# A change to a kernel

A Trainium2 kernel in raw Bass. Each change is traced through the code before it is run; then its result is given, and at the end why.

## The inputs

From the reference program:

~~~python
kernel_name = 'mk_sandwich_d1_jaxref_r8_a41854'
_drawn_inputs = setup_inputs
def setup_inputs(seed: int=0):
    np.random.seed(seed)
    _w = jnp.asarray
    def _L0_attn_setup():
        import jax, jax.numpy as jnp
        import numpy as np
        from jax import lax
        D_MODEL = 128
        STATE_DIM = 64
        BATCH = 4
        SEQ_LEN = 1024
        def _cayley_eigenvalues(a_params, n):
            half = n // 2
            a_full = jnp.zeros((n,), dtype=a_params.dtype)
            a_full = a_full.at[1:half + 1].set(a_params)
            a_full = a_full.at[half + 1:].set(-a_params[::-1][:n - half - 1])
            a_hat = jnp.fft.fft(a_full)
            omega = jnp.imag(a_hat)
            ones = jnp.ones_like(omega)
            num = lax.complex(ones, -omega)
            den = lax.complex(ones, omega)
            return num / den
        key = jax.random.key(seed)
        k1, k2, k3, k4 = jax.random.split(key, 4)
        u = jax.random.normal(k1, (BATCH, SEQ_LEN, D_MODEL), dtype=jnp.float32)
        a_params = jax.random.normal(k2, (STATE_DIM // 2,), dtype=jnp.float32) * 0.1
        B_w = jax.random.normal(k3, (STATE_DIM, D_MODEL), dtype=jnp.float32) / np.sqrt(D_MODEL)
        C_w = jax.random.normal(k4, (D_MODEL, STATE_DIM), dtype=jnp.float32) / np.sqrt(STATE_DIM)
        D = jnp.ones((D_MODEL,), dtype=jnp.float32)
        return {'u': u, 'a_params': a_params, 'B_w': B_w, 'C_w': C_w, 'D': D}
    _L0_attn_in = _L0_attn_setup()
    def _L0_ffn_setup():
        import jax, jax.numpy as jnp
        import numpy as np
        B, S, H = (2, 128, 128)
        E, F = (8, 512)
        GATE_TEMP = 0.1
        key = jax.random.key(seed)
        ks = jax.random.split(key, 6)
        s_h = 1.0 / np.sqrt(H)
        s_f = 1.0 / np.sqrt(F)
        return {'hidden_states': jax.random.normal(ks[0], (B, S, H), dtype=jnp.float32), 'w_router': jax.random.normal(ks[1], (H, E), dtype=jnp.float32) * s_h, 'w_gating': jax.random.normal(ks[2], (H, E), dtype=jnp.float32) * s_h, 'w_gate': jax.random.normal(ks[3], (E, H, F), dtype=jnp.float32) * s_h, 'w_up': jax.random.normal(ks[4], (E, H, F), dtype=jnp.float32) * s_h, 'w_down': jax.random.normal(ks[5], (E, F, H), dtype=jnp.float32) * s_f}
    _L0_ffn_in = _L0_ffn_setup()
    _d = {'L0_attn_u': _L0_attn_in['u'], 'L0_attn_a_params': _L0_attn_in['a_params'], 'L0_attn_B_w': _L0_attn_in['B_w'], 'L0_attn_C_w': _L0_attn_in['C_w'], 'L0_attn_D': _L0_attn_in['D'], 'L0_ffn_w_router': _L0_ffn_in['w_router'], 'L0_ffn_w_gating': _L0_ffn_in['w_gating'], 'L0_ffn_w_gate': _L0_ffn_in['w_gate'], 'L0_ffn_w_up': _L0_ffn_in['w_up'], 'L0_ffn_w_down': _L0_ffn_in['w_down']}
    _x0 = _d['L0_attn_u']
    _d['L0_attn_u'] = jax.random.normal(jax.random.fold_in(jax.random.key(seed), 1), (16, 512, 128), dtype=_x0.dtype)
    del _x0
    return _d
def setup_inputs(seed=0):
    import zlib
    import numpy as np
    out = dict(_drawn_inputs(seed))
    spreads = {'L0_attn_D': (1.0, 0.2)}
    factors = {}
    for name, (base, spread) in spreads.items():
        noise = np.random.default_rng([zlib.crc32(name.encode()), seed]).standard_normal(out[name].shape)
        drawn = base * np.exp(spread * noise) if base else spread * noise
        out[name] = jnp.asarray(drawn.astype(out[name].dtype))
    for name, factor in factors.items():
        out[name] = (out[name] * factor).astype(out[name].dtype)
    return out
~~~

## The kernel

This version passes the check below. Parts that the changes do not touch are left out, as marked.

~~~python
from contextlib import ExitStack
import numpy as np
import concourse.bass as bass
from concourse import mybir
P = 128
NCHUNK, SEQ, D = 16, 512, 128
NT = SEQ // P
NS = 64
E, F = 8, 512
NB = F // P
UNITS = E * NB
WCOLS = 3 * F
LAG = 4
# ... lines 14 to 20 stand in the diff
Y_AT = {"stats_y": 6, "norm_y": 8, "z_a": 11, "z_b": 12, "residual": 12, "stats_x1": 14, "norm_x1": 15, "scale_x1_a": 18,
        "scale_x1_b": 19, "block_xe": 20, "hi_xe": 25, "lo_xe": 26, "logits": 28, "softmax": 29, "peak": 30, "silus": 31}
FIRST_X_AT = {"scale_x_a": 1, "scale_x_b": 2, "turn_x": 3, "hi_x": 4, "du": 4, "lo_x": 5, "bu": 7, "move_b": 7, "merge": 8, "enter_cos": 9, "enter_sin": 9, "scan": 10,
              "leave": 11, "move_sines": 12, "fold": 12, "hi_w": 13, "lo_w": 13, "c": 15, "y": 16}
FIRST_Y_AT = {"turn_y": 17, "stats_y": 17, "var_y": 18, "rstd_y": 18, "own_residual": 20, "stats_x1": 21, "var_x1": 22,
# ... lines 26 to 32 left out
FIRST_HALF, SECOND_HALF = slice(0, SEQ // 2), slice(SEQ // 2, SEQ)
SECOND_OWN_AT = {"silus": 0, "exps": 1, "products": 2, "weights": 3}
# ... lines 35 to 38 left out
    if b == 1:
        return [(2, LATE_Y_AT), (2, Y_AT), (3, X_AT)]
    return [(c, at) for c, at in ((b + 1, Y_AT), (b + 2, X_AT)) if c < NCHUNK]
LN_EPS = 1e-5
# ... lines 43 to 49 stand in the diff
X1S = 3
POOL_LO = (1, 3)
def on_pool(k):
    return k % 4 in POOL_LO
# ... lines 54 to 59 left out
def build(nc, x_in, proj_in, angles_in, d_in, wgate_in, wup_in, wdown_in, out):
# ... lines 61 to 70 left out
    with ExitStack() as ctx:
        def sb(name, shape, dt=f32):
            return ctx.enter_context(nc.sbuf_tensor(name, shape, dt))
        def ps(name):
            return ctx.enter_context(nc.psum_tensor(name, [P, SEQ], f32))
        def sem(name):
            return ctx.enter_context(nc.semaphore(name))
        ident = sb("ident", [P, P])
# ... lines 79 to 89 left out
        hid = sb("hid", [P, RING, SEQ])
# ... lines 91 to 94 left out
        act_hi, act_lo = sb("act_hi", [P, SEQ], f32r), sb("act_lo", [P, SEQ], f32r)
        x_sb, xn = sb("x_sb", [P, 2, NT, D]), sb("xn", [P, NT, D])
        y_sb = sb("y_sb", [P, SEQ])
        v_sb, sum_sb = sb("v_sb", [P, SEQ]), sb("sum_sb", [P, SEQ])
        x1 = sb("x1", [P, X1S, NT, D])
        o_sb = sb("o_sb", [P, NT, D])
        acc_t, ffn = sb("acc_t", [P, SEQ]), sb("ffn", [P, NT, D])
        trig = sb("trig", [P, SEQ])
        mix_t, feat, y_tok = sb("mix_t", [P, SEQ]), sb("feat", [P, SEQ]), sb("y_tok", [P, NT, D])
# ... lines 104 to 111 stand in the diff
        gmax, gsum = sb("gmax", [P, NT, 2]), sb("gsum", [P, NT, 2])
        pr, psum_, den = sb("pr", [P, NT, E]), sb("psum_", [P, NT]), sb("den", [P, NT])
        minus_mean = sb("minus_mean", [P, NT, 2])
        var_eps2, rstd2, shift2 = sb("var_eps2", [P, NT]), sb("rstd2", [P, NT]), sb("shift2", [P, NT])
        y_shift = sb("y_shift", [P, 2, NT])
        stats, stats3 = stats13[:, 0:NT], stats13[:, NT:]
        mv, mv3 = mv13[:, 0:NT], mv13[:, NT:]
        var_eps, var_eps3 = var_eps13[:, 0:NT], var_eps13[:, NT:]
        rstd, rstd3 = rstd13[:, 0:NT], rstd13[:, NT:]
        shift, shift3 = shift13[:, 0:NT], shift13[:, NT:]
        proj = o_sb[:].rearrange("p j d -> p (j d)")[:, 0:PROJ]
# ... lines 123 to 127 left out
        m_ps = ps("m_ps")
        n_ps = ps("n_ps")
        angle_loaded, small_loaded, out_free = sem("angle_loaded"), sem("small_loaded"), sem("out_free")
        x_loaded = [sem("x_loaded0"), sem("x_loaded1")]
        w_loaded = [[sem(f"w_loaded{s}_{i}") for i in range(PIECES)] for s in range(2)]
        w_hi_done, w_lo_done = sem("w_hi_done"), sem("w_lo_done")
        const_ready = sem("const_ready")
        proj_split, omega_ready, trig_link, trig_ready = sem("proj_split"), sem("omega_ready"), sem("trig_link"), sem("trig_ready")
        cw_stored, cw_spread = sem("cw_stored"), [sem(f"cw_spread{i}") for i in range(4)]
        mix_link, stat_ready, norm_link, fin_stat, fin_norm = sem("mix_link"), sem("stat_ready"), sem("norm_link"), sem("fin_stat"), sem("fin_norm")
        soft_link = sem("soft_link")
        var_ready, rstd_ready = sem("var_ready"), sem("rstd_ready")
        xn_ready, xn_turned = sem("xn_ready"), sem("xn_turned")
        parts_ready, sines_moved = sem("parts_ready"), sem("sines_moved")
        b_moved, bu_merged = sem("b_moved"), sem("bu_merged")
        first_link = sem("first_link")
        act_hi_ready, act_lo_ready, du_ready = sem("act_hi_ready"), sem("act_lo_ready"), sem("du_ready")
        bu_ready, w_ready, mixed_ready, y_ready = sem("bu_ready"), sem("w_ready"), sem("mixed_ready"), sem("y_ready")
        y_turned, shift_ready, z_ready, x1_ready = sem("y_turned"), sem("shift_ready"), sem("z_ready"), sem("x1_ready")
        x1_shift_ready = sem("x1_shift_ready")
        xe_turned, xe_hi_ready, xe_lo_ready = sem("xe_turned"), sem("xe_hi_ready"), sem("xe_lo_ready")
        logits_ready, raw_read, lg_ready, silus_ready = sem("logits_ready"), sem("raw_read"), sem("lg_ready"), sem("silus_ready")
        cw_ready, cw_t_ready, gate_scaled = sem("cw_ready"), sem("cw_t_ready"), sem("gate_scaled")
        x_stat, x_link, x_rstd, x1n_ready = sem("x_stat"), sem("x_link"), sem("x_rstd"), sem("x1n_ready")
        x_blocked, x_stored, xt_loaded = sem("x_blocked"), sem("x_stored"), sem("xt_loaded")
        y_blocked, y_stored, y_loaded = sem("y_blocked"), sem("y_stored"), sem("y_loaded")
# ... lines 154 to 159 stand in the diff
        minus_ready, lo_made, w_lo_act = sem("minus_ready"), sem("lo_made"), sem("w_lo_act")
        g_done, u_done, gate_ready, hid_ready = sem("g_done"), sem("u_done"), sem("gate_ready"), sem("hid_ready")
        hi_ready, lo_dve, lo_pool = sem("hi_ready"), sem("lo_dve"), sem("lo_pool")
        down_done, part_ready, part_added = sem("down_done"), sem("part_ready"), sem("part_added")
        end_link, end_half, end_half_turned, end_pair = sem("end_link"), sem("end_half"), sem("end_half_turned"), sem("end_pair")
        end_down, end_sum, end_centred = sem("end_down"), sem("end_sum"), sem("end_centred")
        fin_link, fin_turned, fin_var, fin_rstd = sem("fin_link"), sem("fin_turned"), sem("fin_var"), sem("fin_rstd")
        fin_stored, fin_loaded = sem("fin_stored"), sem("fin_loaded")
        fin_shift, fin_z, fin_ready = sem("fin_shift"), sem("fin_z"), sem("fin_ready")
# ... lines 169 to 179 left out
        def _(sp):
# ... lines 181 to 184 left out
            def wait_staged(e, i):
                n = PIECES * (e - 2) + i
                if 0 <= n < PE_PIECES:
                    sp.wait_ge(w_lo_act, n + 1)
                elif n >= PE_PIECES:
                    sp.wait_ge(w_lo_done, n + 1 - PE_PIECES)
# ... lines 191 to 268 left out
            sp.dma_start(proj, proj_in).then_inc(small_loaded, 16)
            sp.dma_start(d_col[:], d_in).then_inc(small_loaded, 16)
# ... lines 271 to 309 left out
        def _(pe):
# ... lines 311 to 314 left out
            def turn(dst, src):
                for j in range(NT):
                    last = nc.tensor.transpose(dst[:, j * P:(j + 1) * P], src(j), ident[:])
                return last
            def make_lo(n):
                e, cols = n // PIECES, slice(n % PIECES * F, (n % PIECES + 1) * F)
                dst = lo_home(n)
                pe.wait_ge(w_hi_done, n + 1)
                if n >= 3:
# ... lines 324 to 337 stand in the diff
            def early_c(tiles):
                for j in tiles:
                    last = nc.tensor.matmul(y_home[j][:, 0:P], v_sb[:, j * P:(j + 1) * P], proj[:, P:P + D],
                                            start=False, stop=True)
# ... lines 342 to 344 left out
            def early_turn_xe(dst, tiles):
                for i, j in enumerate(tiles):
# ... lines 347 to 353 left out
            def mix_bu(c):
# ... lines 355 to 361 left out
                nc.tensor.matmul(m_ps[:], proj_lo[:, 0:P], act_lo[:], start=False, stop=True).then_inc(bu_ready, 1)
# ... lines 363 to 368 left out
            def first_turn_x():
                pe.wait_ge(xn_ready, 2)
                pe.wait_ge(raw_read, 1)
                turn(n_ps, lambda j: xn[:, j, :]).then_inc(xn_turned, 1)
            def first_turn_y():
                pe.wait_ge(y_ready, 2)
                turn(n_ps, lambda j: y_sb[:, j * P:(j + 1) * P]).then_inc(y_turned, 1)
            def first_turn_xe():
                pe.wait_ge(x1n_ready, 1)
                turn(n_ps, lambda j: xn[:, j, :]).then_inc(xe_turned, 1)
# ... lines 379 to 386 left out
            def turn_out_last(c, par):
# ... lines 388 to 390 left out
                nc.tensor.transpose(n_ps[:, P:2 * P], acc[:, par, P:2 * P], ident[:]).then_inc(end_half_turned, 1)
                pe.wait_ge(part_added, ADDS * (c + 1))
                nc.tensor.transpose(u_ps[0][:, 0:P], acc[:, par, 2 * P:3 * P], ident[:])
                nc.tensor.transpose(u_ps[0][:, P:2 * P], acc[:, par, 3 * P:], ident[:]).then_inc(fin_turned, 1)
            def wait_piece(e, i):
                n = PIECES * e + i
                if n < PE_PIECES:
                    pe.wait_ge(w_lo_act, n + 1)
                else:
                    pe.wait_ge(w_lo_done, n + 1 - PE_PIECES)
            def gate_up(c, par, k, first):
                e, b, buf = k // NB, k % NB, k % 2
                for dst, off, used, done in ((g_ps[buf], 0, gate_ready, g_done), (u_ps[buf], F, hid_ready, u_done)):
# ... lines 404 to 407 left out
                    cols = slice(off + b * P, off + (b + 1) * P)
                    exact(dst[:], w_hi[:, e, cols], w_lo[:, e, cols], xe_hi[:, par, :],
                          xe_lo[:, par, :]).then_inc(done, 1)
            def down(c, k, first):
# ... lines 412 to 421 left out
                cols = slice(2 * F + b * D, 2 * F + (b + 1) * D)
# ... lines 423 to 425 left out
            def down_last(k, cols):
# ... lines 427 to 439 left out
                wide = slice(2 * F + b * D, 2 * F + (b + 1) * D)
                last = exact((y_ps[1] if head else m_ps)[:, 0:HALF], w_hi[:, E - 1, wide], w_lo[:, E - 1, wide],
                             hid_hi[:, slot(c, k), cols], hid_lo[:, slot(c, k), cols], start=b == 0, stop=b == NB - 1)
                if k == UNITS - 1:
                    last.then_inc(end_down, 1)
            pe.wait_ge(angle_loaded, 16)
# ... lines 446 to 472 stand in the diff
                    if k >= 2:
                        pe.wait_ge(used, k - 1)
                    elif k == 1:
                        pe.wait_ge(y_ready, 1)
                    for i in range(2):
                        b = 2 * (k % 2) + i
                        wide = slice(off + b * P, off + (b + 1) * P)
                        last = exact(dst[:, i * HALF:(i + 1) * HALF], w_hi[:, 0, wide], w_lo[:, 0, wide],
                                     xe_hi[:, 0, cols], xe_lo[:, 0, cols])
                        if k == 1 and off == 0 and i == 0:
                            pe.wait_ge(xn_half, 2)
                            early_turn_xe(m_ps, (2, 3)).then_inc(xe_turned, 1)
                    last.then_inc(done, 1)
            def item_down(k):
# ... lines 487 to 490 left out
                    pe.wait_ge(lo_dve, lo_count(k))
                for i in range(2):
                    b = 2 * (k % 2) + i
                    wide, part = slice(2 * F + b * D, 2 * F + (b + 1) * D), slice(i * HALF, (i + 1) * HALF)
# ... lines 495 to 501 stand in the diff
                for k in range(UNITS):
                    if first and k == 2:
                        pe.wait_ge(router_split, 1)
                        mix_logits(0)
                    if first and k < NB:
                        item_gate_up(k)
# ... lines 508 to 515 stand in the diff
                    elif not first:
                        down(c - 1, k - LAG + UNITS, False)
                    for m, at in stages(c):
                        if k == at.get("bu"):
                            mix_bu(m)
# ... lines 521 to 537 left out
        def _(act):
            def round_piece(e, i):
                act.wait_ge(w_loaded[e % 2][i], 16 * (e // 2 + 1))
                cols = slice(i * F, (i + 1) * F)
                nc.scalar.activation(w_hi[:, e, cols], stage[:, e % 2, cols], ACT.Copy).then_inc(w_hi_done, 1)
            def keep_lo(n):
# ... lines 544 to 558 stand in the diff
                act.wait_ge((xe_half_turned, xe_turned)[h], 1)
                nc.scalar.activation(xe_hi[:, 0, (FIRST_HALF, SECOND_HALF)[h]], (n_ps, m_ps)[h][:, 0:HALF],
                                     ACT.Copy).then_inc((xe_half_hi, xe_hi_ready)[h], 1)
            def mix_scale_x(c, tiles):
                if tiles[0] == 0:
                    act.wait_ge(x_shift, c + 1)
# ... lines 565 to 568 left out
                    if c == 2:
                        act.wait_ge(xn_turned, 2)
# ... lines 571 to 573 left out
                if tiles[-1] == NT - 1:
                    last.then_inc(xn_ready, 1)
            def mix_hi_x(c):
                if c == 1:
                    act.wait_ge(xn_turned, 2)
# ... lines 579 to 582 left out
                nc.scalar.activation(act_hi[:], src[:], ACT.Copy).then_inc(act_hi_ready, 1)
            def mix_du(c):
# ... lines 585 to 589 left out
                nc.scalar.activation(y_sb[:], src[:], ACT.Copy, scale=d_col[:]).then_inc(du_ready, 1)
            def mix_move_b(c):
                act.wait_ge(bu_ready, c + 1)
                nc.scalar.activation(b_small, m_ps[NS:P, :], ACT.Copy).then_inc(b_moved, 1)
            def mix_move_sines(c):
                act.wait_ge(parts_ready, c)
                nc.scalar.activation(w_sin, m_ps[NS:P, :], ACT.Copy).then_inc(sines_moved, 1)
            def mix_hi_w(c):
                act.wait_ge(w_ready, c + 1)
                nc.scalar.activation(act_hi[0:NS, :], v_sb[0:NS, :], ACT.Copy).then_inc(act_hi_ready, 1)
# ... lines 600 to 619 left out
            def mix_hi_xe(c):
# ... lines 621 to 625 left out
                nc.scalar.activation(xe_hi[:, c % 2, :], src[:], ACT.Copy).then_inc(xe_hi_ready, 1)
# ... lines 627 to 644 left out
            def hid_high(c, k, first):
# ... lines 646 to 648 left out
                nc.scalar.activation(hid_hi[:, slot(c, k), :], hid[:, slot(c, k), :], ACT.Copy).then_inc(hi_ready, 1)
            act.wait_ge(const_ready, 4)
            nc.scalar.activation(ang[:, 6:7], ident[:, 0:1], ACT.Silu)
            nc.scalar.activation(minus[:], ident[:], ACT.Copy, scale=-1.0).then_inc(minus_ready, 1)
            act.wait_ge(small_loaded, 32)
            nc.scalar.activation(proj[:, P + D + E:], proj[:, P + D + E:], ACT.Copy, scale=GATE_SHARP).then_inc(gate_scaled, 1)
            nc.scalar.activation(proj_hi[:, 0:NS], proj[:, 0:NS], ACT.Copy)
            nc.scalar.activation(proj_hi[:, P:], proj[:, P:P + D], ACT.Copy)
# ... lines 657 to 684 stand in the diff
                        early_hi_xe(1)
                    silu(c, k, first)
                    if k >= 1:
                        hid_high(c, k - 1, first)
                    elif not first:
                        hid_high(c - 1, UNITS - 1, False)
                    if first and k in LATE_SPLITS:
                        n = PE_PIECES + LATE_SPLITS.index(k)
# ... lines 693 to 732 left out
        def _(dve):
# ... lines 734 to 737 left out
            def mean_var_1(st, m, ve, link, at):
                dve.wait_ge(link, at + 1)
                nc.vector.tensor_tensor(m[:], st[:, :, 1:3], st[:, :, 4:6], ALU.add)
                nc.vector.tensor_tensor(ve[:], st[:, :, 1], st[:, :, 4], ALU.subtract).then_inc(link, 1)
# ... lines 742 to 746 left out
            def mean_var_3(m, ve, link, at):
                dve.wait_ge(link, at + 3)
                return nc.vector.scalar_tensor_tensor(out=ve[:], in0=m[:, :, 1], scalar=LN_EPS, in1=ve[:],
                                                      op0=ALU.add, op1=ALU.add)
# ... lines 751 to 763 left out
            def early_moments(tiles):
                at = marks[0]
                mean_var(stats13[:, tiles], mv13[:, tiles], var_eps13[:, tiles], head_link, at - 1).then_inc(var_ready, 1)
                marks[0] += 2
            def first_var(n):
                mean_var(stats, mv, var_eps, first_link, 3 * (n - 1)).then_inc(var_ready, 1)
            def first_residual():
                dve.wait_ge(rstd_ready, 6)
                shifts(y_shift[:, 1], mv, rstd).then_inc(shift_ready, 1)
# ... lines 773 to 779 left out
            def early_shift_x():
                dve.wait_ge(rstd_ready, 1)
                shifts(shift[:], mv, rstd).then_inc(x_shift, 1)
            def block_x(c):
                dve.wait_ge(xn_ready, c + 1)
# ... lines 785 to 788 left out
                nc.vector.transpose(mix_t[:], xn[:].rearrange("p j d -> p (j d)")).then_inc(x_blocked, 1)
# ... lines 790 to 793 left out
            def block_xe(c):
# ... lines 795 to 798 left out
                nc.vector.transpose(acc_t[:], xn[:].rearrange("p j d -> p (j d)")).then_inc(xe_blocked, 1)
            def mix_lo_x(c):
# ... lines 801 to 804 left out
                nc.vector.tensor_tensor(act_lo[:], src[:], act_hi[:].bitcast(f32), ALU.subtract).then_inc(act_lo_ready, 1)
            def mix_merge(c):
                dve.wait_ge(b_moved, c)
                nc.vector.tensor_tensor(m_ps[0:NS, :], m_ps[0:NS, :], b_small, ALU.add).then_inc(bu_merged, 1)
# ... lines 809 to 813 left out
            def mix_enter_sin(c):
                nc.vector.tensor_tensor(v_sb[NS:P, :], m_ps[0:NS, :], trig[NS:P, :], ALU.mult).then_inc(mix_link, 1)
            def mix_scan(c):
                dve.wait_ge(mix_link, scan_link(c, 1))
                nc.vector.tensor_tensor_scan(sum_sb[:], v_sb[:], v_sb[:], 0.0, ALU.add, ALU.bypass).then_inc(mix_link, 1)
            def mix_leave(c):
                dve.wait_ge(mix_link, scan_link(c, 2))
                nc.vector.tensor_tensor(m_ps[:], sum_sb[:], trig[:], ALU.mult).then_inc(parts_ready, 1)
            def mix_fold(c):
                dve.wait_ge(sines_moved, c)
                nc.vector.tensor_tensor(v_sb[0:NS, :], m_ps[0:NS, :], w_sin, ALU.add).then_inc(w_ready, 1)
            def mix_lo_w(c):
                dve.wait_ge(w_ready, c + 1)
                dve.wait_ge(act_hi_ready, 2 * c)
                nc.vector.tensor_tensor(act_hi[NS:P, :], v_sb[0:NS, :], act_hi[0:NS, :].bitcast(f32),
                                        ALU.subtract).then_inc(act_lo_ready, 1)
            def mix_y(c):
                dve.wait_ge(mixed_ready, c + 1)
                nc.vector.tensor_tensor(y_sb[:], m_ps[:], y_sb[:], ALU.add).then_inc(y_ready, 1)
# ... lines 833 to 842 left out
            def shift_x1(c):
                dve.wait_ge(rstd_ready, 5 + 2 * c)
                shifts(shift[:], mv, rstd).then_inc(x1_shift_ready, 1)
            def mix_lo_xe(c):
                dve.wait_ge(xe_hi_ready, c + 1)
                src = n_ps if c == 1 else feat
                nc.vector.tensor_tensor(xe_lo[:, c % 2, :], src[:], xe_hi[:, c % 2, :].bitcast(f32),
                                        ALU.subtract).then_inc(xe_lo_ready, 1)
# ... lines 851 to 854 left out
            def mix_softmax_in(c):
# ... lines 856 to 861 left out
                nc.vector.tensor_tensor(lg[:].rearrange("p j r e -> p j (r e)"), parts[:, :, 0, :], parts[:, :, 1, :],
                                        ALU.add).then_inc(soft_link, 1)
            def mix_peak(c):
# ... lines 865 to 869 left out
                nc.vector.tensor_tensor(groups(lg), groups(lg), wide(gmax[:].rearrange(pair), E),
                                        ALU.subtract).then_inc(lg_ready, 1)
# ... lines 872 to 887 left out
            def mix_weights(c):
                at = SOFT_LINKS * c + 6
                dve.wait_ge(soft_link, at)
                nc.vector.scalar_tensor_tensor(out=den[:], in0=den[:], scalar=MIX_EPS, in1=psum_[:],
                                               op0=ALU.mult, op1=ALU.add).then_inc(soft_link, 1)
# ... lines 893 to 925 left out
            def hidden(c, k, first):
# ... lines 927 to 934 left out
                nc.vector.tensor_tensor(hid[:, slot(c, k), :], gate[:, k % 2, :], u_ps[k % 2][:], ALU.mult).then_inc(hid_ready, 1)
            def hid_low(c, k, first):
# ... lines 937 to 942 left out
                nc.vector.tensor_tensor(hid_lo[:, slot(c, k), :], hid[:, slot(c, k), :], hid_hi[:, slot(c, k), :].bitcast(f32),
                                        ALU.subtract).then_inc(lo_dve, 1)
            def weigh(c, par, e, first):
                dve.wait_ge(down_done, UNITS * c + NB * (e + 1))
# ... lines 947 to 956 left out
            links = [0]
            def then(ins, *meanwhile):
                links[0] += 1
                ins.then_inc(trig_link, 1)
                for step in meanwhile:
                    step()
                dve.wait_ge(trig_link, links[0])
            w, w2, r, norm = (ang[:, i:i + 1] for i in range(4))
            nc.vector.memset(half[:], -0.5).then_inc(out_free, 16)
            nc.vector.memset(pair_mean[:, :, 0], 0.5)
# ... lines 967 to 1039 stand in the diff
                return nc.vector.tensor_tensor_scan(mix_t[:, cols], v_sb[:, cols], v_sb[:, cols], begin, ALU.add, ALU.bypass)
            def leave(cols):
                return nc.vector.tensor_tensor(v_sb[:, cols], mix_t[:, cols], trig[:, cols], ALU.mult)
            def add_z(j):
                return nc.vector.scalar_tensor_tensor(out=x1[:, 0, j, :], in0=y_home[j][:, 0:P],
                                                      scalar=rstd[:, j:j + 1], in1=x_sb[:, 0, j, :], op0=ALU.mult, op1=ALU.add)
            def keep_shift(tiles):
                return nc.vector.scalar_tensor_tensor(out=y_shift[:, 0, tiles], in0=mv[:, tiles, 0], scalar=-1.0,
                                                      in1=rstd[:, tiles], op0=ALU.mult, op1=ALU.mult)
            def scale_x1(j):
                return nc.vector.tensor_scalar(xn[:, j, :], x1[:, 0, j, :], mv[:, j, 0:1], rstd[:, j:j + 1], ALU.subtract,
                                               ALU.mult)
            def lo_xe(src, cols):
                return nc.vector.tensor_tensor(xe_lo[:, 0, cols], src[:, 0:HALF], xe_hi[:, 0, cols].bitcast(f32),
                                               ALU.subtract)
            dve.wait_ge(trig_half, 1)
# ... lines 1056 to 1069 stand in the diff
            nc.vector.bn_stats(stats[:, 0, :], y_home[0][:, 0:P])
            mark(nc.vector.bn_stats(stats[:, 1, :], y_home[1][:, 0:P]))
            early_moments(slice(0, 2))
            dve.wait_ge(bu_read, 1)
            summed = mark(run_sum(SECOND_HALF, mix_t[:, HALF - 1:HALF]))
            dve.wait_ge(head_link, summed)
            leave(SECOND_HALF).then_inc(w_ready, 1)
# ... lines 1077 to 1097 left out
            keep_shift(slice(2, 4)).then_inc(y_ready, 1)
# ... lines 1099 to 1102 left out
            lo_xe(n_ps, FIRST_HALF).then_inc(xe_half_lo, 1)
# ... lines 1104 to 1106 left out
            def body(c, par, first, last):
                for k in range(UNITS):
                    if first and k == 1:
                        dve.wait_ge(xe_hi_ready, 1)
                        lo_xe(m_ps, SECOND_HALF).then_inc(xe_lo_ready, 1)
# ... lines 1112 to 1116 left out
                    if first and k == 0:
                        dve.wait_ge(rstd_ready, 5)
                        shifts(shift3[:], mv3, rstd3).then_inc(x_shift, 1)
# ... lines 1120 to 1201 left out
            nc.vector.tensor_tensor(acc[:, end, FIRST_HALF], acc[:, end, FIRST_HALF], y_part[:, last_part, FIRST_HALF],
                                    ALU.add).then_inc(end_half, 1)
# ... lines 1204 to 1208 left out
            nc.vector.tensor_tensor(acc[:, end, SECOND_HALF], acc[:, end, SECOND_HALF], y_part[:, last_part, SECOND_HALF],
                                    ALU.add).then_inc(part_added, 1)
# ... lines 1211 to 1213 left out
            for j in range(NT):
                src = (n_ps if j < NT // 2 else u_ps[0])[:, j % 2 * P:(j % 2 + 1) * P]
                nc.vector.tensor_scalar(o_sb[:, j, :], src, mv2[:, j, 0:1], None, ALU.subtract).then_inc(end_centred, 1)
# ... lines 1217 to 1225 left out
        def _(pool):
            def split_piece(e, i):
                pool.wait_ge(w_hi_done, PIECES * e + i + 1)
                cols = slice(i * F, (i + 1) * F)
                nc.gpsimd.tensor_tensor(w_lo[:, e, cols], stage[:, e % 2, cols], w_hi[:, e, cols].bitcast(f32),
                                        ALU.subtract).then_inc(w_lo_done, 1)
            def early_rstd(n, tiles=slice(0, NT)):
                pool.wait_ge(var_ready, n)
                nc.gpsimd.tensor_tensor(rstd13[:, tiles], var_eps13[:, tiles], half[:, tiles], ALU.pow).then_inc(rstd_ready, 1)
            def moments(st, m, ve, link, at):
                nc.gpsimd.tensor_tensor(m[:], st[:, :, 1:3], st[:, :, 4:6], ALU.add)
                nc.gpsimd.tensor_tensor(ve[:], st[:, :, 1], st[:, :, 4], ALU.subtract).then_inc(link, 1)
# ... lines 1238 to 1241 left out
                nc.gpsimd.tensor_scalar(ve[:], ve[:], 0.25, LN_EPS, ALU.mult, ALU.add).then_inc(link, 1)
                pool.wait_ge(link, at + 3)
                nc.gpsimd.tensor_tensor(ve[:], ve[:], m[:, :, 1], ALU.add).then_inc(link, 1)
                pool.wait_ge(link, at + 4)
            def mix_norm_x(c):
# ... lines 1247 to 1250 left out
                nc.gpsimd.tensor_tensor(shift3[:], mv3[:, :, 0], rstd3[:], ALU.mult).then_inc(x_shift, 1)
# ... lines 1252 to 1373 left out
~~~

## The check

Each version is built for the chip and then run in the instruction-level simulator with its race detector on. The run must end, and the outputs must be finite and agree with the reference within bounds. A version can fail by a data race, a semaphore race, a deadlock, NaN or inf, wrong values, a read of memory that it has not written, or a refusal by the build. The simulator fills memory that was never written with NaN and refuses most reads of bytes that still belong to an earlier tile. The race detector takes semaphore waits and drains, with what follows from them, as order. Queue order serves between TensorE's matmuls and transposes, except in the row-tile case below; on another engine it does not order a compute instruction's write after an earlier compute instruction's read, whatever the distance. It also counts as data races, when nothing orders them, two engines on one PSUM bank and 32-partition quadrant, reads included; two matmuls from different row tiles of one tiling mode into one bank and quadrant; and two Pool instructions in which different Q7 cores both read or both write the same 16 partitions, the cores being counted from each operand's start partition. A wait on an engine's compute instruction covers its earlier compute instructions. Most reads of SBUF or PSUM bytes last written under another tensor's name are refused, padding included.

## Change 1, to the kernel above

~~~diff
--- before.py
+++ after.py
@@ -14,7 +14,8 @@
 RING = 5
 GATE_SHARP = 10.0
 PIECES = WCOLS // F
-PE_PIECES = 9
+PE_PIECES = 7
+STEP = 16
 X_AT = {"load_x": 0, "stats_x": 4, "norm_x": 6, "scale_x_a": 9, "scale_x_b": 10, "block_x": 11, "hi_x": 16, "du": 17,
         "lo_x": 17, "bu": 19, "move_b": 19, "merge": 19, "enter_cos": 20, "enter_sin": 21, "scan": 22, "leave": 23,
         "move_sines": 24, "fold": 24, "hi_w": 25, "lo_w": 26, "c": 28, "y": 30, "block_y": 31}
@@ -43,7 +44,7 @@
 MIX_EPS = 1e-9
 HALF = SEQ // 2
 WARM = 7
-LATE_SPLITS = (3, 4, 5, 6, 7, 9, 11, 13, 14, 15, 17, 19, 21, 23, 25)
+LATE_SPLITS = (3, 4, 5, 6, 7, 9, 11, 13, 14, 15, 17, 19, 21, 23, 25, 26, 27)
 SMALL = 32
 PROJ = P + D + 2 * E
 STORED = 16 * (D // SMALL)
@@ -104,8 +105,8 @@
         proj_hi, proj_lo = sb("proj_hi", [P, P + D], f32r), sb("proj_lo", [P, P + D], f32r)
         router = sb("router", [P, 2, 2 * E], f32r)
         ang = sb("ang", [P, 8])
-        low = sb("low", [P, 2, SMALL + 1])
-        high = sb("high", [P, 2, 4])
+        low = sb("low", [P, 3, STEP + 1])
+        high = sb("high", [P, 2])
         stats2, mv13 = sb("stats2", [P, NT, 6]), sb("mv13", [P, 2 * NT, 2])
         var_eps13, rstd13, shift13 = sb("var_eps13", [P, 2 * NT]), sb("rstd13", [P, 2 * NT]), sb("shift13", [P, 2 * NT])
         lg, e_neg, e_pos = (sb(n, [P, NT, 2, E]) for n in ("lg", "e_neg", "e_pos"))
@@ -154,6 +155,7 @@
         xe_blocked, xe_stored, xet_loaded = sem("xe_blocked"), sem("xe_stored"), sem("xet_loaded")
         fin_tile, head_link = sem("fin_tile"), sem("head_link")
         trig_half, w_half, x_copied, diag_ready = sem("trig_half"), sem("w_half"), sem("x_copied"), sem("diag_ready")
+        x_pair = sem("x_pair")
         x_shift, bu_read, y_half_made = sem("x_shift"), sem("bu_read"), sem("y_half_made")
         xn_half, xe_half_turned, xe_half_hi, xe_half_lo = (sem(n) for n in ("xn_half", "xe_half_turned", "xe_half_hi", "xe_half_lo"))
         first_bias, router_split = sem("first_bias"), sem("router_split")
@@ -324,14 +326,14 @@
                     pe.wait_ge(w_lo_act, n - 2)
                 nc.tensor.matmul(dst[:], ident[:], stage[:, e % 2, cols], start=True, stop=False)
                 nc.tensor.matmul(dst[:], minus[:], w_hi[:, e, cols], start=False, stop=True).then_inc(lo_made, 1)
-            def early_turn_x():
-                pe.wait_ge(xn_ready, 1)
-                turn(n_ps, lambda j: xn[:, j, :]).then_inc(xn_turned, 1)
-            def early_bu():
-                pe.wait_ge(small_loaded, 32)
-                pe.wait_ge(trig_link, 1)
-                pe.wait_ge(x_copied, 1)
-                nc.tensor.matmul(m_ps[:], proj[:, 0:P], hid[:, 0, :], start=True, stop=True).then_inc(bu_ready, 1)
+            def early_turn_x(tiles):
+                pe.wait_ge((x_pair, xn_ready)[tiles[0] // 2], 1)
+                for j in tiles:
+                    last = nc.tensor.transpose(n_ps[:, j * P:(j + 1) * P], xn[:, j, :], ident[:])
+                return last
+            def early_bu(cols):
+                pe.wait_ge(x_copied, 1 if cols == FIRST_HALF else 2)
+                return nc.tensor.matmul(m_ps[:, cols], proj[:, 0:P], hid[:, 0, cols], start=True, stop=True)
             def early_skip(tiles):
                 for j in tiles:
                     nc.tensor.matmul(y_home[j][:, 0:P], hid[:, 0, j * P:(j + 1) * P], diag, start=True, stop=False)
@@ -446,27 +448,30 @@
             nc.tensor.matmul(m_ps[:, 0:1], angles[:, 0:P], angles[:, P:], start=True, stop=True).then_inc(omega_ready, 1)
             pe.wait_ge(const_ready, 4)
             keep_warm(WARM)
-            early_turn_x()
             pe.wait_ge(minus_ready, 1)
             make_lo(0)
-            early_bu()
+            early_turn_x((0, 1))
+            early_turn_x((2, 3)).then_inc(xn_turned, 1)
+            pe.wait_ge(small_loaded, 32)
+            pe.wait_ge(trig_link, 1)
+            early_bu(FIRST_HALF)
+            early_bu(SECOND_HALF).then_inc(bu_ready, 1)
             make_lo(1)
-            make_lo(2)
             pe.wait_ge(diag_ready, 1)
             early_skip((0, 1))
             pe.wait_ge(w_half, 1)
             early_c((0, 1)).then_inc(y_half_made, 1)
+            make_lo(2)
             make_lo(3)
             pe.wait_ge(bu_read, 1)
             early_skip((2, 3))
-            make_lo(4)
             pe.wait_ge(w_ready, 1)
             early_c((2, 3)).then_inc(y_turned, 1)
-            for n in range(5, 8):
-                make_lo(n)
+            make_lo(4)
+            make_lo(5)
             pe.wait_ge(xn_half, 1)
             early_turn_xe(n_ps, (0, 1)).then_inc(xe_half_turned, 1)
-            make_lo(8)
+            make_lo(6)
             def item_gate_up(k):
                 cols = FIRST_HALF if k < 2 else SECOND_HALF
                 for dst, off, used, done in ((g_ps[k % 2], 0, gate_ready, g_done), (u_ps[k % 2], F, hid_ready, u_done)):
@@ -495,7 +500,7 @@
                     last = exact(y_ps[0][:, FIRST_HALF if k < 2 else SECOND_HALF], w_hi[:, 0, wide], w_lo[:, 0, wide],
                                  hid_hi[:, k, part], hid_lo[:, k, part], start=b == 0, stop=b == NB - 1)
                 last.then_inc(down_done, 1)
-            pe.wait_ge(w_lo_act, 8)
+            pe.wait_ge(w_lo_act, PE_PIECES)
             pe.wait_ge(xe_half_hi, 1)
             pe.wait_ge(xe_half_lo, 1)
             def body(c, par, first, last):
@@ -508,8 +513,6 @@
                     else:
                         gate_up(c, par, k, first)
                     if first and NB <= k < 2 * NB:
-                        if k == NB:
-                            pe.wait_ge(w_lo_act, PE_PIECES)
                         item_down(k - NB)
                     elif k >= LAG:
                         down(c, k - LAG, first)
@@ -544,15 +547,13 @@
                 e, cols = n // PIECES, slice(n % PIECES * F, (n % PIECES + 1) * F)
                 act.wait_ge(lo_made, n + 1)
                 nc.scalar.activation(w_lo[:, e, cols], lo_home(n)[:], ACT.Copy).then_inc(w_lo_act, 1)
-            def early_norm_x():
-                act.wait_ge(x_shift, 1)
-                for j in range(NT):
+            def early_norm_x(tiles):
+                for j in tiles:
                     last = nc.scalar.activation(xn[:, j, :], x_sb[:, 0, j, :], ACT.Identity, bias=shift[:, j:j + 1],
                                                 scale=rstd[:, j:j + 1])
-                last.then_inc(xn_ready, 1)
-            def early_copy_x():
-                act.wait_ge(xn_turned, 1)
-                nc.scalar.activation(hid[:, 0, :], n_ps[:], ACT.Copy).then_inc(x_copied, 1)
+                last.then_inc((x_pair, xn_ready)[tiles[0] // 2], 1)
+            def early_copy_x(cols):
+                nc.scalar.activation(hid[:, 0, cols], n_ps[:, cols], ACT.Copy).then_inc(x_copied, 1)
             def early_diag():
                 nc.scalar.activation(diag, ident[:], ACT.Copy, scale=d_col[:]).then_inc(diag_ready, 1)
             def early_hi_xe(h):
@@ -657,28 +658,28 @@
             nc.scalar.activation(proj_lo[:, NS:P], proj[:, 0:NS], ACT.Copy)
             act.wait_ge(gate_scaled, 1)
             nc.scalar.activation(router[:, 0, :], proj[:, P + D:], ACT.Copy).then_inc(proj_split, 1)
-            early_norm_x()
             round_piece(0, 0)
+            act.wait_ge(x_shift, 1)
+            early_norm_x((0, 1))
+            early_norm_x((2, 3))
+            keep_lo(0)
+            act.wait_ge(xn_turned, 1)
+            early_copy_x(FIRST_HALF)
+            early_copy_x(SECOND_HALF)
             round_piece(0, 1)
-            early_copy_x()
             early_diag()
             round_piece(0, 2)
+            keep_lo(1)
             round_piece(1, 0)
-            keep_lo(0)
             round_piece(1, 1)
-            keep_lo(1)
-            round_piece(1, 2)
             keep_lo(2)
             keep_lo(3)
+            round_piece(1, 2)
+            round_piece(2, 0)
             keep_lo(4)
-            round_piece(2, 0)
-            round_piece(2, 1)
             keep_lo(5)
-            round_piece(2, 2)
+            early_hi_xe(0)
             keep_lo(6)
-            keep_lo(7)
-            early_hi_xe(0)
-            keep_lo(8)
             def body(c, par, first, last):
                 for k in range(UNITS):
                     if first and k == 1:
@@ -967,73 +968,90 @@
             nc.vector.memset(pair_mean[:, :, 1], 1.0 / D)
             nc.vector.memset(minus_mean[:, :, 0], -0.5)
             nc.vector.memset(minus_mean[:, :, 1], 1.0 / D)
-            slope = sum_sb
-            v_cos, v_sin = v_sb, x1[:, 1].rearrange("p j d -> p (j d)")
-            nc.vector.memset(low[:, 0, 0:1], 1.0)
-            nc.vector.memset(low[:, 1, 0:1], 0.0).then_inc(const_ready, 1)
+            turn = v_sb[:, 0:2 * STEP].rearrange("p (h n) -> p h n", h=2)
+            coarse = [sum_sb[:, i * P:i * P + 2 * (STEP + 1)].rearrange("p (h n) -> p h n", h=2) for i in range(2)]
+            squares = sum_sb[:, 2 * P:2 * P + 2 * (STEP + 1)].rearrange("p (h n) -> p h n", h=2)
+            steps_a = sum_sb[:, 3 * P:3 * P + 2 * STEP].rearrange("p (h n) -> p h n", h=2)
+            steps_t = v_sb[:, 2 * STEP:4 * STEP].rearrange("p (h n) -> p h n", h=2)
+            part_a, part_b = (x1[:, i].rearrange("p j d -> p (j d)")[:, 0:HALF] for i in (1, 2))
+            nc.vector.memset(low[:, 0, 0:1], 0.0)
+            nc.vector.memset(low[:, 1, 0:1], 1.0)
+            nc.vector.memset(low[:, 2, 0:1], 0.0).then_inc(const_ready, 1)
             dve.wait_ge(const_ready, 2)
             dve.wait_ge(omega_ready, 1)
-            co, si = low[:, 0, 1:2], low[:, 1, 1:2]
+            co, si = low[:, 1, 1:2], low[:, 2, 1:2]
             then(nc.vector.tensor_copy(w, m_ps[:, 0:1]))
             then(nc.vector.tensor_tensor(w2, w, w, ALU.mult))
             nc.vector.tensor_scalar(co, w2, -1.0, 1.0, ALU.mult, ALU.add)
             then(nc.vector.tensor_scalar(r, w2, 1.0, None, ALU.add))
             then(nc.vector.reciprocal(r, r))
             nc.vector.scalar_tensor_tensor(out=si, in0=w, scalar=-2.0, in1=r, op0=ALU.mult, op1=ALU.mult)
+            nc.vector.scalar_tensor_tensor(out=low[:, 0, 1:2], in0=w, scalar=2.0, in1=r, op0=ALU.mult, op1=ALU.mult)
             then(nc.vector.tensor_tensor(co, co, r, ALU.mult), lambda: mix_stats_x(0))
-            def unit(n, *meanwhile):
-                co, si = low[:, 0, n:n + 1], low[:, 1, n:n + 1]
-                then(nc.vector.tensor_tensor(norm, si, si, ALU.mult), *meanwhile[0:1])
-                then(nc.vector.scalar_tensor_tensor(out=norm, in0=co, scalar=co, in1=norm, op0=ALU.mult,
-                                                    op1=ALU.add), *meanwhile[1:2])
-                then(nc.vector.tensor_scalar(norm, norm, -0.5, 1.5, ALU.mult, ALU.add), *meanwhile[2:3])
+            def square_norm():
+                then(nc.vector.tensor_tensor(norm, low[:, 2, 2:3], low[:, 2, 2:3], ALU.mult))
+                links[0] += 1
+                nc.vector.scalar_tensor_tensor(out=norm, in0=low[:, 1, 2:3], scalar=low[:, 1, 2:3], in1=norm,
+                                               op0=ALU.mult, op1=ALU.add).then_inc(trig_link, 1)
+            def to_unit(n):
+                dve.wait_ge(trig_link, links[0])
+                then(nc.vector.tensor_scalar(norm, norm, -1.0, 2.0, ALU.mult, ALU.add))
                 then(nc.vector.tensor_scalar(low[:, :, n:n + 1], low[:, :, n:n + 1], norm, None, ALU.mult))
             steps_x = {(1, 0): [lambda: mean_var_1(stats, mv, var_eps, mix_link, 0)],
                        (1, 1): [lambda: mean_var_2(mv, var_eps, mix_link, 0)],
-                       (2, 0): [lambda: mean_var_3(mv, var_eps, mix_link, 0).then_inc(var_ready, 1)],
-                       (8, 0): [early_shift_x]}
+                       (2, 0): [lambda: mean_var_3(mv, var_eps, mix_link, 0).then_inc(var_ready, 1)]}
             n = 1
-            while n < SMALL:
+            while n < STEP:
                 if n == 4:
-                    unit(4)
-                co, si = low[:, 0, n:n + 1], low[:, 1, n:n + 1]
+                    to_unit(4)
+                co, si = low[:, 1, n:n + 1], low[:, 2, n:n + 1]
                 old, new = slice(1, n + 1), slice(n + 1, 2 * n + 1)
-                nc.vector.tensor_scalar(v_cos[:, old], low[:, 1, old], si, None, ALU.mult)
-                then(nc.vector.tensor_scalar(v_sin[:, old], low[:, 0, old], si, None, ALU.mult),
+                then(nc.vector.tensor_scalar(turn[:, :, 0:n], low[:, 0:2, old], si, None, ALU.mult),
                      *steps_x.get((n, 0), ()))
-                nc.vector.scalar_tensor_tensor(out=low[:, 0, new], in0=low[:, 0, old], scalar=co, in1=v_cos[:, old],
-                                               op0=ALU.mult, op1=ALU.subtract)
-                then(nc.vector.scalar_tensor_tensor(out=low[:, 1, new], in0=low[:, 1, old], scalar=co,
-                                                    in1=v_sin[:, old], op0=ALU.mult, op1=ALU.add),
+                if n == 2:
+                    square_norm()
+                nc.vector.scalar_tensor_tensor(out=low[:, 1:3, new], in0=low[:, 1:3, old], scalar=co,
+                                               in1=turn[:, :, 0:n], op0=ALU.mult, op1=ALU.add)
+                then(nc.vector.scalar_tensor_tensor(out=low[:, 0, new], in0=low[:, 0, old], scalar=co,
+                                                    in1=turn[:, 1, 0:n], op0=ALU.mult, op1=ALU.subtract),
                      *steps_x.get((n, 1), ()))
                 n *= 2
-            nc.vector.tensor_copy(trig[0:NS, 0:n], low[0:NS, 0, 0:n])
-            nc.vector.tensor_copy(trig[NS:P, 0:n], low[NS:P, 1, 0:n])
-            nc.vector.tensor_scalar(slope[0:NS, 0:n], low[0:NS, 1, 0:n], -1.0, None, ALU.mult)
-            then(nc.vector.tensor_copy(slope[NS:P, 0:n], low[NS:P, 0, 0:n]))
-            co, si = low[:, 0, n:n + 1], low[:, 1, n:n + 1]
-            level = 0
-            while n < SEQ // 2:
-                old, new = slice(0, n), slice(n, 2 * n)
-                co2, si2 = high[:, 0, level:level + 1], high[:, 1, level:level + 1]
-                nc.vector.tensor_tensor(norm, si, si, ALU.mult)
-                nc.vector.scalar_tensor_tensor(out=si2, in0=si, scalar=2.0, in1=co, op0=ALU.mult, op1=ALU.mult)
-                nc.vector.tensor_scalar(v_cos[:, old], slope[:, old], si, None, ALU.mult)
-                then(nc.vector.tensor_scalar(v_sin[:, old], trig[:, old], si, None, ALU.mult))
-                nc.vector.scalar_tensor_tensor(out=co2, in0=co, scalar=co, in1=norm, op0=ALU.mult, op1=ALU.subtract)
-                turn = nc.vector.scalar_tensor_tensor(out=trig[:, new], in0=trig[:, old], scalar=co, in1=v_cos[:, old],
-                                                      op0=ALU.mult, op1=ALU.add)
-                steep = nc.vector.scalar_tensor_tensor(out=slope[:, new], in0=slope[:, old], scalar=co,
-                                                       in1=v_sin[:, old], op0=ALU.mult, op1=ALU.subtract)
-                if 2 * n == SEQ // 2:
-                    turn.then_inc(trig_half, 1)
-                    links[0] += 1
-                    steep.then_inc(trig_link, 1)
-                else:
-                    then(steep)
-                co, si = co2, si2
-                level += 1
-                n *= 2
+            last = low[:, 1:3, :]
+            for level in range(3):
+                nxt = coarse[level % 2]
+                nc.vector.tensor_tensor(squares, last, last, ALU.mult)
+                if level == 0:
+                    early_shift_x()
+                links[0] += 1
+                nc.vector.scalar_tensor_tensor(out=nxt[:, 1], in0=last[:, 1], scalar=2.0, in1=last[:, 0],
+                                               op0=ALU.mult, op1=ALU.mult).then_inc(trig_link, 1)
+                dve.wait_ge(trig_link, links[0])
+                then(nc.vector.tensor_tensor(nxt[:, 0], squares[:, 0], squares[:, 1], ALU.subtract))
+                last = nxt
+            ahead, there = coarse[1], slice(STEP, STEP + 1)
+            c_far, s_far = high[:, 0:1], high[:, 1:2]
+            nc.vector.tensor_tensor(squares, last, last, ALU.mult)
+            nc.vector.scalar_tensor_tensor(out=ahead[0:NS, 1], in0=last[0:NS, 1], scalar=-2.0, in1=last[0:NS, 0],
+                                           op0=ALU.mult, op1=ALU.mult)
+            then(nc.vector.scalar_tensor_tensor(out=ahead[NS:P, 0], in0=last[NS:P, 1], scalar=2.0, in1=last[NS:P, 0],
+                                                op0=ALU.mult, op1=ALU.mult))
+            nc.vector.tensor_tensor(ahead[0:NS, 0], squares[0:NS, 0], squares[0:NS, 1], ALU.subtract)
+            then(nc.vector.tensor_tensor(ahead[NS:P, 1], squares[NS:P, 0], squares[NS:P, 1], ALU.subtract))
+            def square(t):
+                return t.rearrange("p (a b) -> p a b", b=STEP)
+            def coarse_by(t, h):
+                return t[:, h, 0:STEP].unsqueeze(2).broadcast_to([P, STEP, STEP])
+            def fine_by(h):
+                return low[:, h, 0:STEP].unsqueeze(1).broadcast_to([P, STEP, STEP])
+            def products(t):
+                nc.vector.tensor_tensor(square(part_a), coarse_by(t, 0), fine_by(1), ALU.mult)
+                return nc.vector.tensor_tensor(square(part_b), coarse_by(t, 1), fine_by(2), ALU.mult)
+            then(products(ahead))
+            nc.vector.tensor_tensor(trig[:, FIRST_HALF], part_a, part_b, ALU.add).then_inc(trig_half, 1)
+            nc.vector.scalar_tensor_tensor(out=s_far, in0=last[:, 1, there], scalar=2.0, in1=last[:, 0, there],
+                                           op0=ALU.mult, op1=ALU.mult)
+            links[0] += 1
+            nc.vector.tensor_tensor(c_far, squares[:, 0, there], squares[:, 1, there], ALU.subtract).then_inc(trig_link, 1)
             def enter(cols):
                 return nc.vector.tensor_tensor(v_sb[:, cols], m_ps[:, cols], trig[:, cols], ALU.mult)
             def run_sum(cols, begin):
@@ -1056,14 +1074,21 @@
             dve.wait_ge(bu_ready, 1)
             entered = mark(enter(FIRST_HALF))
             dve.wait_ge(trig_link, links[0])
-            nc.vector.tensor_scalar(v_sin[:, FIRST_HALF], slope[:, FIRST_HALF], si, None, ALU.mult).then_inc(trig_link, 1)
+            links[0] += 1
+            nc.vector.tensor_scalar(steps_t, ahead[:, :, 0:STEP], s_far, None, ALU.mult).then_inc(trig_link, 1)
             dve.wait_ge(head_link, entered)
             summed = mark(run_sum(FIRST_HALF, 0.0))
+            dve.wait_ge(trig_link, links[0])
+            nc.vector.scalar_tensor_tensor(out=steps_a[:, 0], in0=ahead[:, 0, 0:STEP], scalar=c_far, in1=steps_t[:, 1],
+                                           op0=ALU.mult, op1=ALU.add)
+            links[0] += 1
+            nc.vector.scalar_tensor_tensor(out=steps_a[:, 1], in0=ahead[:, 1, 0:STEP], scalar=c_far, in1=steps_t[:, 0],
+                                           op0=ALU.mult, op1=ALU.subtract).then_inc(trig_link, 1)
             dve.wait_ge(head_link, summed)
             leave(FIRST_HALF).then_inc(w_half, 1)
-            dve.wait_ge(trig_link, links[0] + 1)
-            nc.vector.scalar_tensor_tensor(out=trig[:, SECOND_HALF], in0=trig[:, FIRST_HALF], scalar=co,
-                                           in1=v_sin[:, FIRST_HALF], op0=ALU.mult, op1=ALU.add).then_inc(trig_ready, 1)
+            dve.wait_ge(trig_link, links[0])
+            then(products(steps_a))
+            nc.vector.tensor_tensor(trig[:, SECOND_HALF], part_a, part_b, ALU.add).then_inc(trig_ready, 1)
             dve.wait_ge(trig_ready, 1)
             enter(SECOND_HALF).then_inc(bu_read, 1)
             dve.wait_ge(y_half_made, 1)
~~~

### Trace

1. Hunks in order.
 - Constants: `PE_PIECES` 9 to 7, new `STEP = 16`, and `LATE_SPLITS` grows from 15 to 17 entries.
 - Buffers: `low` becomes [P,3,17], `high` becomes [P,2]. New semaphore `x_pair`.
 - TensorE: `early_turn_x` by pairs into `n_ps`, `early_bu` by halves into `m_ps`, and `make_lo` reordered to 0..6. The wait before `body` becomes 7, and the wait at `k == NB` goes.
 - ScalarE: `early_norm_x` and `early_copy_x` split; `round_piece` and `keep_lo` reordered.
 - VectorE: the trig build is rewritten with `turn` and `steps_t` in `v_sb`, `coarse`, `squares` and `steps_a` in `sum_sb`, and `part_a`, `part_b` in `x1`. The first-half and second-half sequence changes around `enter`, `run_sum` and `leave`.

2. Piece counts. There are E*PIECES = 24 pieces, and 24 - 7 = 17 entries in `LATE_SPLITS`. Index 0 (k=3) gives n=7; index 8 (k=14) gives n=15, whose gate use is at unit 20; index 15 (k=26) gives n=22, needed at unit 28; index 16 (k=27) gives n=23, whose down use is later. The counts meet their users. The Pool loop that calls `split_piece` and the sync loads are left out, so they cannot be checked; of the sync side's use of `PE_PIECES` only `wait_staged` is printed.

3. Can TensorE and ScalarE block each other? TensorE's `make_lo(0)` needs `w_hi_done` 1, given by `round_piece(0, 0)`, now ahead of the norms. `early_turn_x((0, 1))` waits `x_pair` 1 and the second pair `xn_ready` 1, both issued by ScalarE before `keep_lo(0)`. The copies follow `xn_turned` and give `x_copied` 1 and 2. `make_lo(3)` needs `w_hi_done` 4 and `w_lo_act` 1; `round_piece(1, 0)` is behind `keep_lo(1)`, which needs only `make_lo(1)`. `make_lo(5)` needs `w_hi_done` 6 and `w_lo_act` 3; `make_lo(6)` needs 7 and 4, and `round_piece(2, 0)` and `keep_lo(3)` precede `early_hi_xe(0)`. No cycle exists among these.

4. Removed wait `w_lo_act` 9 at `k == NB`: `pe.wait_ge(w_lo_act, PE_PIECES)` ahead of `body` now covers all seven pieces. The two `early_bu` matmuls both start in bank `m_ps`. The second clears written bits over the bank but not data, per the Trainium skill's PSUM page, and neither accumulates. The old angle column there has been read, by `pe.wait_ge(trig_link, 1)`.

5. Doubling loop, algebra. Rows of `low` are -s, c, s with column 0 = (0, 1, 0). At n=1, `turn` = (-s·s1, c·s1); rows 1:3 become c·c1 - s·s1 and s·c1 + c·s1; row 0 becomes -s·c1 - c·s1. At n=2 `square_norm` stores |z2|², adding a counted increment without a wait; the following `then` waits past it. At n=4 `to_unit` scales column 4 by 2 - |z2|². At n=8 `new` is 9:17, exactly the width 17. Reads of `turn` follow a `then` wait.

6. Squarings. Levels 0, 1, 2 write `coarse[0]`, `coarse[1]`, `coarse[0]`, so `last` is `coarse[0]` and `ahead` is `coarse[1]`, not aliased. `sum_sb` offsets: 0:34, 128:162, 256:290 and 384:416, disjoint. `squares` is rewritten only after a `then` wait covering its readers. The upper partitions of `ahead` take (s, c) and the lower take (c, -s), matching the product form c·c' - s·s' and s·c' + c·s'. `early_shift_x` waits for `rstd_ready`, whose cause was issued in the n=2 step.

7. Is `v_sb` free as scratch? `turn` occupies columns 0:32 and its last reader is waited on inside the loop, before `enter`. `steps_t = v_sb[:, 2 * STEP:4 * STEP]` is columns 32:64, and its first write falls in the later sequence. `enter(FIRST_HALF)` writes `v_sb[:, cols]` with `cols` = 0:256, which includes 32:64.

8. That sequence as issued on VectorE:
 - `entered = mark(enter(FIRST_HALF))` writes `v_sb` 0:256.
 - `dve.wait_ge(trig_link, links[0])` reaches only the `c_far` increment, made before `enter`.
 - `nc.vector.tensor_scalar(steps_t, ...)` writes `v_sb` 32:64 and increments `trig_link`.
 - `dve.wait_ge(head_link, entered)` covers `enter` only.
 - `run_sum(FIRST_HALF, 0.0)` reads `v_sb` 0:256 as both scan inputs.
 - The wait on the new `trig_link` value comes only after this scan.
 So the scan reads columns 32:64 just after `steps_t` wrote them, with no semaphore wait between that covers that write. The Trainium skill's Vector engine page says a same-engine read after write is not made safe by the pipeline drain and needs a semaphore. The `steps_t` write over `enter`'s output also has no wait between the two writes that covers `enter`.

9. Is there another line that could order it? `head_link` value `entered` belongs to an instruction issued earlier than `steps_t`, and completion of an earlier one says nothing of a later one. The removed version put this product in `v_sin`, which was `x1[:, 1]`, outside `v_sb`. No printed wait that covers the `steps_t` write stands between.

10. A second clash in the same bytes. `steps_a[:, 0]` and `steps_a[:, 1]` read `steps_t`; then `dve.wait_ge(head_link, summed)` waits on the scan, issued before both, and `leave(FIRST_HALF)` writes `v_sb` 0:256. The second `steps_a` increment is waited on only after `leave`. This is a write after an earlier read on VectorE, which queue order does not cover.

11. Values as well. Even in strict queue order, 32 of the 256 scan inputs would be twiddle products instead of `m_ps * trig`, so the prefix sums from column 32 on would be wrong; `run_sum(SECOND_HALF, mix_t[:, HALF - 1:HALF])` carries the error into the second half.

12. Remaining places. `products(steps_a)` follows a wait on `steps_a`'s link; `part_a` and `part_b` are rewritten after `trig[:, FIRST_HALF]` was read from them, and the `trig_link` waits for `c_far` cover that add. `high` is written before its scalar reads, behind the same link. All these close.

13. Weighing. The unordered accesses to `v_sb` columns 32:64 stand in straight-line code and arise on every schedule. The wrong numbers of step 11 are the same fault seen later, at the output. The race is expected to be reported first, with `steps_t` against `enter` or the first-half scan.

Verdict before the run: it fails with a data race (chance of passing: 3 in 100).

### Result

The version failed with a data race.

~~~text
RaceCondition: Single-core race (core 0)
WRITE(v_sb) without proper synchronization with prior op WRITE(v_sb) which is DVE instruction #62, but this WRITE is only synchronized with DVE instructions through #61.
Prior Instruction I-12020 : DVE TensorTensor wait:S[bu_ready]>=1 out=[dt.float32@v_sb_set:[[512, 128], [1, 256]]] in=[dt.float32@m_ps_set:[[512, 128], [1, 256]], dt.float32@trig_set:[[512, 128], [1, 256]]] op=AluOpType.mult  update:S[head_link]++1
Current Instruction I-12022 : DVE TensorScalarPtr wait:S[trig_link]>=27 out=[dt.float32@v_sb_set+32:[[512, 128], [1, 32]]] in=[dt.float32@sum_sb_set+128:[[512, 128], [17, 2], [1, 16]], dt.float32@high_set+1:[[2, 128], [1, 1]]] op0=AluOpType.mult reverse0=False op1=AluOpType.bypass reverse1=False apply_transpose=False is_tensor_scalar_addr=False is_scalar_tensor_tensor=False is_tensor_tensor_scan=False negate_second_output=False  update:S[trig_link]++1
~~~

## Trying a fix

Step 8 found it: I-12020 is `enter(FIRST_HALF)`, I-12022 the `steps_t` product at `v_sb_set+32`; `trig_link` 27 reaches only #61, not #62. Step 10's clash shares these bytes. `steps_t` needs bytes outside `v_sb`'s first half; `sum_sb` 416:448, beside `steps_a`, meets no other printed scratch.

~~~diff
--- before.py
+++ after.py
@@ -973,5 +973,5 @@
             squares = sum_sb[:, 2 * P:2 * P + 2 * (STEP + 1)].rearrange("p (h n) -> p h n", h=2)
             steps_a = sum_sb[:, 3 * P:3 * P + 2 * STEP].rearrange("p (h n) -> p h n", h=2)
-            steps_t = v_sb[:, 2 * STEP:4 * STEP].rearrange("p (h n) -> p h n", h=2)
+            steps_t = sum_sb[:, 3 * P + 2 * STEP:3 * P + 4 * STEP].rearrange("p (h n) -> p h n", h=2)
             part_a, part_b = (x1[:, i].rearrange("p j d -> p (j d)")[:, 0:HALF] for i in (1, 2))
             nc.vector.memset(low[:, 0, 0:1], 0.0)
~~~

`steps_t` no longer meets `enter`, the scan or `leave` in memory, which also restores the 32 scan inputs. Its own readers still wait on `trig_link`, and no tensor or count grows. `sum_sb` 416:448 is next written by `mix_move_b`, well after those readers. What remains is what the early stop hid: the new TensorE order against the left-out `lo_home` banks, the left-out Pool and sync loops, and the accuracy of the new tables. A pass is more likely than not. Chance of passing: 77 in 100.

The patched version passed the check.

The run confirms that, with `steps_t` in `sum_sb` 416:448, the order and values satisfy the check; the patched version was not run on a chip. The patch cures both the reported pair and step 10's clash by separating the bytes. It adds no wait and gives up no part of the change. The printed code shows no other place to mend. The forecast left the `lo_home` banks and the Pool and sync loops open as unprinted.

## Why change 1 failed

The deciding rule comes from the message: a VectorE write over an earlier VectorE write needs synchronization with that write. Before the change the product went to `v_sin` in `x1[:, 1]`, which shares no bytes with `v_sb`, so no wait against `enter` was needed.

A chip would be harmed too, by the code itself. In queue order, 32 of the 256 inputs of `run_sum(FIRST_HALF, 0.0)` are twiddle products. In the opposite order `enter` would overwrite all 32 columns of `steps_t` before `steps_a` reads it. Neither order was run.

The trace in hindsight. The verdict was right; step 8 decided it, with step 7 giving the column overlap. The last sentence of step 13 names the reported pair, `steps_t` and `enter`. Step 2 left the Pool loop and the sync loads unchecked, since they are not printed; the pass of the patched version suggests that they agree with 7 pieces in the simulator. The clash in step 10 and the wrong sums in step 11 were not reached by the failing run. The patched version has neither, since `steps_t` no longer lies in `v_sb`.

To carry over. When a scratch view is carved out of a buffer, compare its columns with the other accesses to that buffer before, during and after the scratch's use. An overlapping access before its first write or after its last read needs an order that covers the clashing instruction, for instance a wait on it or, if it is a compute instruction, on a later compute instruction of its engine, where at least one of the two accesses writes. Between a write of the scratch and its last read, another write to its bytes destroys the scratch values, and a read meant for the buffer's own data gets the scratch values, even when all is ordered.
